# A change to a kernel

A Trainium2 kernel in raw Bass. Each change is traced through the code before it is run; then its result is given, and at the end why.

## The inputs

From the reference program:

~~~python
kernel_name = 'mk_adj_resnorm_d4_adj_r2_c228e2'
~~~

The reference program's inputs, by name, type and shape:

~~~text
x: float32 [4096, 64]
adj: int32 [4096, 4096]
L0_gnn_entity_embs: float32 [4096, 64]
L0_gnn_W: float32 [64, 64]
L0_gnn_a: float32 [128, 1]
L1_gnn_W: float32 [64, 64]
L1_gnn_a: float32 [128, 1]
L2_gnn_a: float32 [128, 1]
L3_gnn_a: float32 [128, 1]
~~~

## The kernel

This version passes the check below.

~~~python
from contextlib import ExitStack
import concourse.bass as bass
from concourse import mybir
ALU = mybir.AluOpType
ACT = mybir.ActivationFunctionType
AX = mybir.AxisListType
F32 = mybir.dt.float32
BF16 = mybir.dt.bfloat16
U8 = mybir.dt.uint8
I32 = mybir.dt.int32
RMAX = bass.bass_isa.ReduceOp.max
P = 128
SLOPE = (0.2, 0.2, 0.01, 0.2)
ELU, NONE, RELU = "elu", "none", "relu"
OUTPUT = (ELU, ELU, NONE, RELU)
EPS = 1e-5
TINY = 1e-38
MAGIC = float(0x5F3759DF)
def build(nc, x, adj, ent, W0, a0, W1, a1, a2, a3, out):
    N, F = x.shape
    NB = N // P
    SB = 4
    NS = NB // SB
    CW = SB * P
    F1 = F + 1
    RING = 4
    CHUNK = 1024
    NCH = N // CHUNK
    LAYERS = 4
    ctx = ExitStack()
    with ctx:
        def sb(name, shape, dt):
            return ctx.enter_context(nc.sbuf_tensor(name, shape, dt))
        def ps(name):
            return ctx.enter_context(nc.psum_tensor(name, [P, 512], F32))
        def sem(name):
            return ctx.enter_context(nc.semaphore(name))
        h = [sb("h0", [P, NB, F1], F32), sb("h1", [P, NB, F1], F32)]
        agg = sb("agg", [P, NB, F1], F32)
        tmp = sb("tmp", [P, NB, F1], F32)
        identf = sb("identf", [P, P], F32)
        identb = sb("identb", [P, P], BF16)
        onesf = sb("onesf", [P, P], F32)
        picks = sb("picks", [65, P], BF16)
        wmat = sb("wmat", [F, 2, F], F32)
        acol = sb("acol", [F, LAYERS, 2], F32)
        arep = sb("arep", [F, P], F32)
        wt = sb("wt", [F, 2, F], F32)
        wrow = sb("wrow", [P, LAYERS, 2, F], F32)
        E = sb("E", [F1, 2, F1], F32)
        colsum = sb("colsum", [F1, P], F32)
        meanrow = sb("meanrow", [P, F1], F32)
        scol = sb("scol", [P, NB], F32)
        dcol = sb("dcol", [P, NB], F32)
        ycol = sb("ycol", [P, NB], F32)
        st = sb("st", [P, 8, NB], F32)
        ext = sb("ext", [P, 4], F32)
        exta = sb("exta", [P, 4], F32)
        drow = sb("drow", [P, N], F32)
        nat = sb("nat", [P, 2, SB, N], BF16)
        junk = sb("junk", [P, CHUNK], BF16)
        rmax = sb("rmax", [P, SB, NCH], F32)
        sm = sb("sm", [P, 8, SB], F32)
        diag = sb("diag", [P, 2, SB, P], F32)
        xrow = sb("xrow", [P, CW], F32)
        s2hi = sb("s2hi", [65, CW], BF16)
        s2r = sb("s2r", [65, CW], F32)
        s2mid = sb("s2mid", [65, CW], BF16)
        s2rows = sb("s2rows", [65, CW], BF16)
        U = sb("U", [P, RING, CW], F32)
        stg = sb("stg", [P, 2, NB, CW], U8)
        numT = sb("numT", [F1, CW], F32)
        Wp = [ps(f"Wp{i}") for i in range(RING)]
        acc = ps("acc")
        rowp = [ps("rowp0"), ps("rowp1")]
        natp = ps("natp")
        maskT = nc.dram_tensor("maskT", [NB, P, N], U8, kind="Internal").ap()
        loaded = sem("loaded")
        consts = sem("consts")
        setup_pe = sem("setup_pe")
        setup_dve = sem("setup_dve")
        setup_act = sem("setup_act")
        hready = sem("hready")
        stored = sem("stored")
        out_ready = sem("out_ready")
        adj_v = adj.rearrange("(p b) j -> b p j", b=NB)
        nat_j = nat[:, :, :, :].rearrange("p h k (j b) -> p h k b j", b=NB)
        drow_b = drow[:, :].rearrange("p (j b) -> p b j", b=NB)
        x_v = x.rearrange("(p b) f -> p b f", b=NB)
        ent_v = ent.rearrange("(p b) f -> p b f", b=NB)
        out_v = out.rearrange("(p b) f -> p b f", b=NB)
        mask_v = maskT.rearrange("b p i -> p b i")
        L = []
        for l in range(LAYERS):
            L.append({n: sem(f"{n}_{l}") for n in (
                "ext_ready", "ext_all", "diag_d", "drow_mm", "drow_ok", "cs_mm", "cs_ok", "mr_mm", "mr_ok",
                "landed0", "landed1", "landed2", "landed3", "landed4", "landed5", "landed6", "landed7",
                "binned", "diag_ok", "rows_mm", "rows_ev", "res_ok", "rows_ok", "turned", "saved",
                "w_full", "u_full", "p_full", "acc_full", "numt_ok", "nat_mm", "agg_ok",
                "elu_in", "elu_out", "layer")})
        block = ctx.enter_context(nc.Block())
        def src(l):
            return 1 if l == 0 else (l + 1) % 2
        def res(l):
            return 0 if l == 0 else (l + 1) % 2
        def dst(l):
            return 0 if l == 0 else l % 2
        @block.sync
        def _(sp):
            sp.dma_start(h[0][:, :, 0:F], x_v).then_inc(loaded, 16)
            sp.dma_start(h[1][:, :, 0:F], ent_v).then_inc(loaded, 16)
            sp.dma_start(wmat[:, 0, :], W0).then_inc(loaded, 16)
            sp.dma_start(wmat[:, 1, :], W1).then_inc(loaded, 16)
            for l, a in enumerate((a0, a1, a2, a3)):
                for t in range(2):
                    sp.dma_start(acol[:, l, t:t + 1], a[F * t:F * t + F, :]).then_inc(loaded, 16)
            for l in range(LAYERS):
                S = L[l]
                with sp.Fori(0, N - 2 * CW + 1, 2 * CW) as i0:
                    for half in range(2):
                        sp.wait_ge(S["saved"], i0 + (half + 1) * CW)
                        sp.dma_start(mask_v[:, :, bass.ds(i0 + half * CW, CW)], stg[:, half]).then_inc(stored, 16)
            sp.wait_ge(L[LAYERS - 1]["layer"], 1)
            sp.dma_start(out_v, h[dst(LAYERS - 1)][:, :, 0:F]).then_inc(out_ready, 16)
            sp.wait_ge(out_ready, 16)
            sp.wait_ge(stored, 16 * NS * LAYERS)
        @block.gpsimd
        def _(pool):
            nc.gpsimd.memset(identf[:], 0.0).then_inc(consts, 1)
            pool.wait_ge(consts, 1)
            nc.gpsimd.affine_select(out=identf[:], in_=identf[:], compare_op=ALU.not_equal, fill=1.0, base=0,
                                    pattern=[[-1, P]], channel_multiplier=1).then_inc(consts, 1)
            for l in range(LAYERS):
                S = L[l]
                def load(s, half):
                    for k in range(SB):
                        pool.dma_start(nat[:, half, k, :], adj_v[s * SB + k]).then_inc(
                            S[f"landed{half * SB + k}"], 16)
                if l:
                    pool.wait_ge(L[l - 1]["layer"], 1)
                load(0, 0)
                pool.wait_ge(S["ext_ready"], 1)
                nc.gpsimd.partition_all_reduce(exta[:, 0:2], ext[:, 0:2], P, RMAX).then_inc(S["ext_all"], 1)
                with pool.Fori(0, NS // 2) as J:
                    pool.wait_ge(S["turned"], J * 2 * NB)
                    load(J * 2 + 1, 1)
                    pool.wait_ge(S["turned"], J * 2 * NB + NB)
                    load((J * 2 + 2) % NS, 0)
        @block.tensor
        def _(pe):
            pe.wait_ge(setup_dve, 1)
            for m in range(2):
                nc.tensor.matmul(rowp[0][0:F, F * m:F * m + F], wmat[:, m, :], identf[0:F, 0:F],
                                 start=True, stop=True).then_inc(setup_pe, 1)
            for l in range(LAYERS):
                for t in range(2):
                    n = 2 * l + t
                    pe.wait_ge(setup_dve, 2 + n)
                    rhs = wt[:, l, :] if l < 2 else identf[0:F, 0:F]
                    nc.tensor.matmul(rowp[1][:, 0:F], arep[:, :], rhs, start=True, stop=True).then_inc(setup_pe, 1)
            for l in range(LAYERS):
                S = L[l]
                V = h[src(l)]
                e = E[:, 1 if l == 1 else 0, :]
                pe.wait_ge(hready, l + 1)
                for b in range(NB):
                    mm = nc.tensor.matmul(natp[0:F1, 0:P], V[:, b, :], onesf[:, :], start=(b == 0), stop=(b == NB - 1))
                mm.then_inc(S["cs_mm"], 1)
                pe.wait_ge(S["cs_ok"], 1)
                nc.tensor.matmul(natp[:, 0:F1], colsum[:, :], e, start=True, stop=True).then_inc(S["mr_mm"], 1)
                for c in range(N // CW):
                    pe.wait_ge(S["diag_d"], c + 1)
                    if c >= 2:
                        pe.wait_ge(S["drow_ok"], c - 1)
                    nc.tensor.matmul(rowp[c % 2][:, :], onesf[:, :], diag[:, c % 2], start=True, stop=True).then_inc(
                        S["drow_mm"], 1)
                with pe.Fori(0, NS // 2) as J:
                    for half in range(2):
                        s = J * 2 + half
                        pe.wait_ge(S["diag_ok"], s + 1)
                        for q in range(2):
                            mm = nc.tensor.matmul(rowp[q][:, :], onesf[:, :], diag[:, q], start=True, stop=True)
                        mm.then_inc(S["rows_mm"], 1)
                        pe.wait_ge(S["binned"], s * SB + SB)
                        for t in range(NB + 3):
                            if t < NB:
                                for k in range(SB):
                                    mm = nc.tensor.matmul(Wp[t % RING][:, P * k:P * k + P], nat_j[:, half, k, t, :],
                                                          identb[:, :], start=(k == 0), stop=True,
                                                          skip_group_check=True)
                                mm.then_inc(S["turned"], 1)
                            if 0 <= t - 1 < NB:
                                if t == 1:
                                    pe.wait_ge(S["rows_ok"], s + 1)
                                pe.wait_ge(S["saved"], (s * NB + t) * (CW // NB))
                                nc.tensor.matmul(Wp[(t - 1) % RING][:, :], picks[:, :], s2rows[:, :], start=False,
                                                 stop=True, skip_group_check=True).then_inc(S["w_full"], 1)
                            if 0 <= t - 3 < NB:
                                b = t - 3
                                pe.wait_ge(S["p_full"], s * NB + b + 1)
                                mm = nc.tensor.matmul(acc[0:F1, :], V[:, b, :], U[:, b % RING, :], start=(b == 0),
                                                      stop=(b == NB - 1))
                        mm.then_inc(S["acc_full"], 1)
                        pe.wait_ge(S["numt_ok"], s + 1)
                        for k in range(SB):
                            mm = nc.tensor.matmul(natp[:, F1 * k:F1 * k + F1], numT[:, P * k:P * k + P], e,
                                                  start=True, stop=True)
                        mm.then_inc(S["nat_mm"], 1)
        @block.scalar
        def _(act):
            for l in range(LAYERS):
                S = L[l]
                act.wait_ge(S["cs_mm"], 1)
                nc.scalar.activation(colsum[:, :], natp[0:F1, 0:P], ACT.Copy).then_inc(S["cs_ok"], 1)
                act.wait_ge(S["mr_mm"], 1)
                nc.scalar.activation(meanrow[:, :], natp[:, 0:F1], ACT.Copy).then_inc(S["mr_ok"], 1)
                for c in range(N // CW):
                    act.wait_ge(S["drow_mm"], c + 1)
                    nc.scalar.activation(drow_b[:, SB * c:SB * c + SB, :],
                                         rowp[c % 2][:, :].rearrange("p (b j) -> p b j", b=SB), ACT.Copy).then_inc(
                        S["drow_ok"], 1)
                with act.Fori(0, NS // 2) as J:
                    for half in range(2):
                        s = J * 2 + half
                        act.wait_ge(stored, 16 * NS * l + 32 * J)
                        act.wait_ge(S["rows_mm"], s + 1)
                        nc.scalar.activation(s2hi[:, :], rowp[0][0:65, :], ACT.Copy).then_inc(S["rows_ev"], 1)
                        nc.scalar.activation(s2rows[0:1, :], rowp[0][0:1, :], ACT.Copy).then_inc(S["rows_ev"], 1)
                        nc.scalar.activation(xrow[:, :], rowp[1][:, :], ACT.Copy).then_inc(S["rows_ev"], 1)
                        for t in range(NB + 2):
                            if t < NB:
                                act.wait_ge(S["turned"], s * NB + t + 1)
                                nc.scalar.activation(stg[:, half, t, :], Wp[t % RING][:, :], ACT.Relu,
                                                     bias=1.0).then_inc(S["saved"], CW // NB)
                            if t >= 2:
                                b = t - 2
                                act.wait_ge(S["u_full"], s * NB + b + 1)
                                nc.scalar.activation(U[:, b % RING, :], U[:, b % RING, :], ACT.Exp,
                                                     bias=dcol[:, b:b + 1]).then_inc(S["p_full"], 1)
                        act.wait_ge(S["acc_full"], s + 1)
                        nc.scalar.activation(numT[:, :], acc[0:F1, :], ACT.Copy).then_inc(S["numt_ok"], 1)
                        act.wait_ge(S["nat_mm"], s + 1)
                        nc.scalar.activation(agg[:, bass.ts(s, SB), :],
                                             natp[:, 0:SB * F1].rearrange("p (k f) -> p k f", k=SB),
                                             ACT.Copy).then_inc(S["agg_ok"], 1)
                if OUTPUT[l] == ELU:
                    act.wait_ge(S["elu_in"], 1)
                    nc.scalar.activation(tmp[:, :, 0:F], tmp[:, :, 0:F], ACT.Exp).then_inc(S["elu_out"], 1)
        @block.vector
        def _(dve):
            v = nc.vector
            def then_drain(_):
                dve.drain()
            def rows_of(col, n):
                return col.unsqueeze(2).to_broadcast([P, n, F])
            def scores(l):
                for t, (node, col) in enumerate(((h[res(l)], scol), (h[src(l)], dcol))):
                    v.tensor_tensor(tmp[:, :, 0:F], node[:, :, 0:F],
                                    wrow[:, l, t, :].unsqueeze(1).to_broadcast([P, NB, F]), ALU.mult)
                    dve.drain()
                    v.tensor_reduce(col[:, :], tmp[:, :, 0:F], AX.X, ALU.add)
                    dve.drain()
                v.tensor_scalar(ycol[:, :], dcol[:, :], -(1.0 - SLOPE[l]), None, ALU.mult)
                v.tensor_reduce(ext[:, 0:1], dcol[:, :], AX.X, ALU.max)
                v.tensor_reduce(ext[:, 1:2], dcol[:, :], AX.X, ALU.min, negate=True)
                dve.drain().then_inc(L[l]["ext_ready"], 1)
            v.memset(onesf[:], 1.0)
            v.memset(picks[:], 0.0)
            v.memset(s2rows[:], 0.0)
            for b in range(2):
                v.memset(h[b][:, :, F:F1], 1.0)
            dve.drain()
            for r in (0, 32, 64):
                v.memset(picks[r:r + 1, :], 1.0)
            dve.wait_ge(consts, 2)
            v.tensor_copy(identb[:], identf[:])
            dve.wait_ge(loaded, 16 * 12)
            for m in range(2):
                v.tensor_copy(E[:, m, :], identf[0:F1, 0:F1])
            dve.drain()
            v.tensor_copy(E[0:F, 1, 0:F], wmat[:, 1, :])
            dve.drain().then_inc(setup_dve, 1)
            dve.wait_ge(setup_pe, 2)
            v.tensor_copy(wt[:, :, :], rowp[0][0:F, 0:2 * F].rearrange("p (m f) -> p m f", m=2))
            for l in range(LAYERS):
                for t in range(2):
                    n = 2 * l + t
                    v.tensor_scalar(arep[:, :], onesf[0:F, :], acol[:, l, t:t + 1], None, ALU.mult)
                    dve.drain().then_inc(setup_dve, 1)
                    dve.wait_ge(setup_pe, 3 + n)
                    v.tensor_copy(wrow[:, l, t, :], rowp[1][:, 0:F])
                    dve.drain()
            scores(0)
            dve.drain().then_inc(hready, 1)
            for l in range(LAYERS):
                S = L[l]
                slope = SLOPE[l]
                for c in range(NB // SB):
                    if c >= 2:
                        dve.wait_ge(S["drow_mm"], c - 1)
                    v.tensor_tensor(diag[:, c % 2], identf[:, :].unsqueeze(1).to_broadcast([P, SB, P]),
                                    dcol[:, SB * c:SB * c + SB].unsqueeze(2).to_broadcast([P, SB, P]),
                                    ALU.mult).then_inc(S["diag_d"], 1)
                dve.wait_ge(S["ext_all"], 1)
                v.tensor_tensor(ext[:, 2:3], exta[:, 0:1], exta[:, 1:2], ALU.add)
                dve.drain()
                v.tensor_scalar(ext[:, 3:4], ext[:, 2:3], -2.0, -256.0, ALU.mult, ALU.add)
                v.tensor_scalar(exta[:, 2:3], exta[:, 1:2], -1.0, None, ALU.mult)
                dve.drain()
                dve.wait_ge(S["drow_ok"], N // CW)
                dve.wait_ge(S["drow_mm"], N // CW)
                def binarise(half, k, turn):
                    dve.wait_ge(S[f"landed{half * SB + k}"], turn)
                    v.tensor_scalar(nat[:, half, k, :], nat[:, half, k, :], 0.0, ext[:, 3:4], ALU.is_le, ALU.mult)
                    dve.drain().then_inc(S["binned"], 1)
                def row_max(half, k, c):
                    dve.drain()
                    v.tensor_tensor_reduce(junk[:, :], nat[:, half, k, CHUNK * c:CHUNK * c + CHUNK],
                                           drow[:, CHUNK * c:CHUNK * c + CHUNK], 1.0, -3.0e38, ALU.add, ALU.max,
                                           rmax[:, k, c:c + 1])
                def row_terms(s):
                    dve.drain()
                    v.tensor_reduce(sm[:, 0, :], rmax[:, :, :], AX.X, ALU.max)
                    dve.drain()
                    v.tensor_scalar(sm[:, 1, :], sm[:, 0, :], exta[:, 2:3], None, ALU.max)
                    dve.drain()
                    sc = scol[:, bass.ts(s, SB)]
                    v.tensor_tensor(sm[:, 2, :], sm[:, 1, :], sc, ALU.add)
                    dve.drain()
                    v.scalar_tensor_tensor(out=sm[:, 3, :], in0=sm[:, 2, :], scalar=slope, in1=sm[:, 2, :],
                                           op0=ALU.mult, op1=ALU.max)
                    dve.drain()
                    v.scalar_tensor_tensor(out=sm[:, 4, :], in0=sc, scalar=slope, in1=sm[:, 3, :],
                                           op0=ALU.mult, op1=ALU.subtract)
                    v.tensor_scalar(sm[:, 5, :], sc, 1.0 - slope, None, ALU.mult)
                    dve.drain()
                    v.tensor_tensor(diag[:, :, :, :].rearrange("p q k j -> p (q k) j"),
                                    identf[:, :].unsqueeze(1).to_broadcast([P, 2 * SB, P]),
                                    sm[:, 4:6, :].rearrange("p q k -> p (q k)").unsqueeze(2).to_broadcast(
                                        [P, 2 * SB, P]), ALU.mult).then_inc(S["diag_ok"], 1)
                for k in range(SB):
                    binarise(0, k, 16)
                    for c in range(NCH):
                        row_max(0, k, c)
                row_terms(0)
                with dve.Fori(0, NS // 2) as J:
                    for half in range(2):
                        s = J * 2 + half
                        dve.wait_ge(S["rows_ev"], 3 * s + 3)
                        v.tensor_tensor(s2r[:, :], rowp[0][0:65, :], s2hi[:, :], ALU.subtract)
                        dve.drain()
                        v.tensor_copy(s2mid[:, :], s2r[:, :])
                        dve.drain()
                        v.tensor_copy(s2rows[32:33, :], s2mid[32:33, :])
                        v.tensor_tensor(s2rows[64:65, :], s2r[64:65, :], s2mid[64:65, :], ALU.subtract)
                        dve.drain().then_inc(S["rows_ok"], 1)
                        for t in range(NB):
                            dve.wait_ge(S["w_full"], s * NB + t + 1)
                            v.scalar_tensor_tensor(out=U[:, t % RING, :], in0=xrow[:, :], scalar=ycol[:, t:t + 1],
                                                   in1=Wp[t % RING][:, :], op0=ALU.max,
                                                   op1=ALU.add).then_inc(S["u_full"], 1)
                            if t % 8 == 0:
                                binarise(1 - half, t // 8, 16 * J + (16 if half == 0 else 32))
                            if t % 2 == 1:
                                row_max(1 - half, t // 8, t % 8 // 2)
                        row_terms((s + 1) % NS)
                dve.wait_ge(S["agg_ok"], NS)
                dve.wait_ge(S["mr_ok"], 1)
                den = agg[:, :, F:F1].rearrange("p b o -> p (b o)")
                v.tensor_scalar(st[:, 0, :], den, 0.0, None, ALU.is_le)
                dve.drain()
                v.tensor_tensor(tmp[:, :, :], st[:, 0, :].unsqueeze(2).to_broadcast([P, NB, F1]),
                                meanrow[:, :].unsqueeze(1).to_broadcast([P, NB, F1]), ALU.mult)
                dve.drain()
                v.tensor_tensor(agg[:, :, :], agg[:, :, :], tmp[:, :, :], ALU.add)
                dve.drain()
                v.reciprocal(st[:, 1, :], den)
                dve.drain()
                A = agg[:, :, 0:F]
                Z = tmp[:, :, 0:F]
                H = h[res(l)][:, :, 0:F]
                v.tensor_tensor(A, A, rows_of(st[:, 1, :], NB), ALU.mult)
                dve.drain()
                if l == 0:
                    v.tensor_tensor(A, A, H, ALU.add)
                    dve.drain()
                if OUTPUT[l] == ELU:
                    v.tensor_scalar(Z, A, 0.0, None, ALU.min)
                    dve.drain().then_inc(S["elu_in"], 1)
                    dve.wait_ge(S["elu_out"], 1)
                    v.scalar_tensor_tensor(out=A, in0=A, scalar=0.0, in1=Z, op0=ALU.max, op1=ALU.add)
                    dve.drain()
                    v.scalar_tensor_tensor(out=A, in0=A, scalar=-1.0, in1=H, op0=ALU.add, op1=ALU.add)
                elif OUTPUT[l] == RELU:
                    v.scalar_tensor_tensor(out=A, in0=A, scalar=0.0, in1=H, op0=ALU.max, op1=ALU.add)
                else:
                    v.tensor_tensor(A, A, H, ALU.add)
                dve.drain()
                v.tensor_reduce(st[:, 2, :], A, AX.X, ALU.add)
                dve.drain()
                v.tensor_scalar(st[:, 3, :], st[:, 2, :], 1.0 / F, None, ALU.mult)
                dve.drain()
                v.tensor_tensor(A, A, rows_of(st[:, 3, :], NB), ALU.subtract)
                dve.drain()
                v.tensor_tensor(Z, A, A, ALU.mult)
                dve.drain()
                v.tensor_reduce(st[:, 4, :], Z, AX.X, ALU.add)
                dve.drain()
                v.tensor_scalar(st[:, 5, :], st[:, 4, :], 1.0 / F, EPS, ALU.mult, ALU.add)
                dve.drain()
                v.tensor_scalar(st[:, 6, :].bitcast(I32), st[:, 5, :].bitcast(I32), 1, None,
                                ALU.logical_shift_right)
                dve.drain()
                v.tensor_scalar(st[:, 7, :].bitcast(I32), st[:, 6, :].bitcast(I32), -1.0, MAGIC, ALU.mult, ALU.add)
                dve.drain()
                for _ in range(4):
                    v.tensor_tensor(st[:, 6, :], st[:, 7, :], st[:, 7, :], ALU.mult)
                    dve.drain()
                    v.scalar_tensor_tensor(out=st[:, 6, :], in0=st[:, 6, :], scalar=-0.5, in1=st[:, 5, :],
                                           op0=ALU.mult, op1=ALU.mult)
                    dve.drain()
                    v.scalar_tensor_tensor(out=st[:, 7, :], in0=st[:, 6, :], scalar=1.5, in1=st[:, 7, :],
                                           op0=ALU.add, op1=ALU.mult)
                    dve.drain()
                v.tensor_tensor(h[dst(l)][:, :, 0:F], A, rows_of(st[:, 7, :], NB), ALU.mult)
                dve.drain().then_inc(S["layer"], 1)
                if l + 1 < LAYERS:
                    scores(l + 1)
                    dve.drain().then_inc(hready, 1)
_INS = ["x", "adj", "L0_gnn_entity_embs", "L0_gnn_W", "L0_gnn_a", "L1_gnn_W", "L1_gnn_a", "L2_gnn_a", "L3_gnn_a"]
def kernel(**inputs):
    import numpy as _np
    import concourse.bacc as _bacc
    from concourse import mybir as _mybir
    from concourse.bass_utils import run_bass_kernel_spmd as _run
    nc = _bacc.Bacc("TRN2", target_bir_lowering=False, num_devices=1)
    arrays, args = {}, []
    for name in _INS:
        a = _np.ascontiguousarray(inputs[name])
        arrays[f"in_{name}_dram"] = a
        args.append(nc.dram_tensor(f"in_{name}_dram", a.shape, _mybir.dt.from_np(a.dtype), kind="ExternalInput").ap())
    shape = inputs["x"].shape
    res = nc.dram_tensor("out_dram", shape, _mybir.dt.float32, kind="ExternalOutput").ap()
    build(nc, *args, res)
    r = _run(nc, [arrays], core_ids=[0])
    return r.results[0]["out_dram"]
~~~

## The check

Each version is built for the chip and then run in the instruction-level simulator with its race detector on. The run must end, and the outputs must be finite and agree with the reference within bounds. A version can fail by a data race, a semaphore race, a deadlock, NaN or inf, wrong values, a read of memory that it has not written, or a refusal by the build. The simulator fills memory that was never written with NaN and refuses most reads of bytes that still belong to an earlier tile. The race detector takes semaphore waits and drains, with what follows from them, as order. Queue order serves between TensorE's matmuls and transposes, except in the row-tile case below; on another engine it does not order a compute instruction's write after an earlier compute instruction's read, whatever the distance. It also counts as data races, when nothing orders them, two engines on one PSUM bank and 32-partition quadrant, reads included; two matmuls from different row tiles of one tiling mode into one bank and quadrant; and two Pool instructions in which different Q7 cores both read or both write the same 16 partitions, the cores being counted from each operand's start partition. A wait on an engine's compute instruction covers its earlier compute instructions. Most reads of SBUF or PSUM bytes last written under another tensor's name are refused, padding included.

## Change 1, to the kernel above

~~~diff
--- before.py
+++ after.py
@@ -81,7 +81,7 @@
         setup_dve = sem("setup_dve")
         setup_act = sem("setup_act")
         hready = sem("hready")
-        stored = sem("stored")
+        stored = [sem("stored0"), sem("stored1")]
         out_ready = sem("out_ready")
         adj_v = adj.rearrange("(p b) j -> b p j", b=NB)
         nat_j = nat[:, :, :, :].rearrange("p h k (j b) -> p h k b j", b=NB)
@@ -114,16 +114,20 @@
             for l, a in enumerate((a0, a1, a2, a3)):
                 for t in range(2):
                     sp.dma_start(acol[:, l, t:t + 1], a[F * t:F * t + F, :]).then_inc(loaded, 16)
+            for half in range(2):
+                sp.sem_inc(stored[half], 16)
             for l in range(LAYERS):
                 S = L[l]
                 with sp.Fori(0, N - 2 * CW + 1, 2 * CW) as i0:
                     for half in range(2):
                         sp.wait_ge(S["saved"], i0 + (half + 1) * CW)
-                        sp.dma_start(mask_v[:, :, bass.ds(i0 + half * CW, CW)], stg[:, half]).then_inc(stored, 16)
+                        sp.dma_start(mask_v[:, :, bass.ds(i0 + half * CW, CW)], stg[:, half]).then_inc(
+                            stored[half], 16)
             sp.wait_ge(L[LAYERS - 1]["layer"], 1)
             sp.dma_start(out_v, h[dst(LAYERS - 1)][:, :, 0:F]).then_inc(out_ready, 16)
             sp.wait_ge(out_ready, 16)
-            sp.wait_ge(stored, 16 * NS * LAYERS)
+            for half in range(2):
+                sp.wait_ge(stored[half], 16 + 16 * NS // 2 * LAYERS)
         @block.gpsimd
         def _(pool):
             nc.gpsimd.memset(identf[:], 0.0).then_inc(consts, 1)
@@ -142,9 +146,9 @@
                 pool.wait_ge(S["ext_ready"], 1)
                 nc.gpsimd.partition_all_reduce(exta[:, 0:2], ext[:, 0:2], P, RMAX).then_inc(S["ext_all"], 1)
                 with pool.Fori(0, NS // 2) as J:
-                    pool.wait_ge(S["turned"], J * 2 * NB)
+                    pool.wait_ge(S["turned"], J * 2 * NB + NB)
                     load(J * 2 + 1, 1)
-                    pool.wait_ge(S["turned"], J * 2 * NB + NB)
+                    pool.wait_ge(S["turned"], J * 2 * NB + 2 * NB)
                     load((J * 2 + 2) % NS, 0)
         @block.tensor
         def _(pe):
@@ -163,6 +167,7 @@
                 V = h[src(l)]
                 e = E[:, 1 if l == 1 else 0, :]
                 pe.wait_ge(hready, l + 1)
+                pe.sem_inc(S["turned"], NB)
                 for b in range(NB):
                     mm = nc.tensor.matmul(natp[0:F1, 0:P], V[:, b, :], onesf[:, :], start=(b == 0), stop=(b == NB - 1))
                 mm.then_inc(S["cs_mm"], 1)
@@ -222,14 +227,14 @@
                 with act.Fori(0, NS // 2) as J:
                     for half in range(2):
                         s = J * 2 + half
-                        act.wait_ge(stored, 16 * NS * l + 32 * J)
+                        act.wait_ge(stored[half], 16 * NS // 2 * l + 16 * J + 16)
                         act.wait_ge(S["rows_mm"], s + 1)
                         nc.scalar.activation(s2hi[:, :], rowp[0][0:65, :], ACT.Copy).then_inc(S["rows_ev"], 1)
                         nc.scalar.activation(s2rows[0:1, :], rowp[0][0:1, :], ACT.Copy).then_inc(S["rows_ev"], 1)
                         nc.scalar.activation(xrow[:, :], rowp[1][:, :], ACT.Copy).then_inc(S["rows_ev"], 1)
                         for t in range(NB + 2):
                             if t < NB:
-                                act.wait_ge(S["turned"], s * NB + t + 1)
+                                act.wait_ge(S["turned"], s * NB + t + 1 + NB)
                                 nc.scalar.activation(stg[:, half, t, :], Wp[t % RING][:, :], ACT.Relu,
                                                      bias=1.0).then_inc(S["saved"], CW // NB)
                             if t >= 2:
~~~

### Trace

1. The diff, in order. N=4096, NB=32, SB=4, NS=8, CW=512 and CW//NB=16; `binarise(1 - half, t // 8, ...)` with four k values agrees with NB=32.
 - `stored` becomes two semaphores, one per half of `stg`.
 - The sync engine gets `sp.sem_inc(stored[half], 16)` for both halves before the layer loop, and each mask DMA increments its own half's semaphore.
 - The last wait becomes one per half, 16 + 16*NS//2*LAYERS.
 - The two Pool waits on `turned` each rise by NB.
 - The tensor engine gets `pe.sem_inc(S["turned"], NB)` after its `hready` wait.
 - The Activation wait on `stored` becomes per half, at 16*NS//2*l + 16*J + 16.
 - The Activation wait on `turned` rises by NB.
 No tile, PSUM bank or shape changes.

2. Semaphore count and names. Per layer: nine up to `mr_ok`, eight `landed`, eight from `binned` to `saved`, seven to `agg_ok`, three more, giving 35, so 140 for four layers. The globals were eight and are now nine, giving 149. That is below the 256 on the core, of which some are reserved, so there is likely room. Uses of `stored` are the seed, the mask DMA, the final wait and the Activation wait; all four are indexed now, so no list reaches an instruction.

3. Values of `stored[half]`. The seed gives 16. Each layer has NS//2=4 trips, and each trip issues one DMA per half with +16. Before the `stg[half]` write of layer l, trip J, the DMAs of that half already due number 4l+J, so the value is 16+64l+16J. The wait evaluates as (16*8//2)*l + 16J + 16, which is the same.
 - l=0, J=0: 16, met by the seed alone.
 - l=0, J=1: 32, the seed plus the J=0 DMA.
 - l=1, J=0: 80, the seed plus four DMAs.
 - l=3, J=3: 16+192+48=256, fifteen DMAs.
 - Final wait: 16+64*4=272, sixteen DMAs.
 Every threshold equals the full count.

4. Can two DMAs on one half's semaphore be in flight together and fill a threshold with partial engine counts? The DMA for trip J+1 is issued after `sp.wait_ge(S["saved"], i0 + (half + 1) * CW)`. With i0=1024(J+1), half 0 needs 1024(J+1)+512, which is 16 for each of 32 tiles in s=2J+2. Those tiles are written after the Activation wait that requires the trip-J DMA complete. So one DMA per semaphore is outstanding. Across halves two may run together, but their semaphores differ. The partial-increment hazard the Trainium skill describes for two DMAs sharing one semaphore does not arise.

5. Can the seed race with a DMA increment or a wait? The seed is issued on the sync queue ahead of every mask DMA. The first such DMA also needs `saved` at 512, which needs Activation to pass its wait at 16, which only the seed can meet. So the seed precedes the DMA by that chain. The same holds for half 1 with `saved` at 1024. The Trainium skill says a DMA semaphore "must be 0 at first DMA use"; here it is 16. The increments only add, and the consumers count the 16 in, so the arithmetic stands; whether the builder enforces that rule is not shown in the code.

6. Did the old combined wait order anything else? At half 0 of trip J it required both halves of trip J-1. What needs protection is `stg[half]` being reused while its DMA still reads, and `maskT` columns being rewritten by the next layer. Half 0 always writes columns i0..i0+511 and half 1 the next 512, so the same columns recur only through the same half. Layer 1, half 1, trip 0 is gated by `stored[1]` at 80, which includes layer 0's half-1 DMA to columns 512..1023. Closed by `act.wait_ge(stored[half], ...)`, taken before the `saved` increments that release the DMA.

7. Values of `turned`. Each layer has its own semaphore, so no residue carries over. The seed gives 32, and afterwards each tile adds 1: 32+32s+t+1 after tile t of step s.
 - Activation, s=0, t=0: wait 33, the seed plus the first tile group.
 - s=3, t=10: 96+10+1+32=139, correct.
 - s=7, t=31: 224+32+32=288, the final value.
 - Pool, J=0: first wait 32, the seed; then 64, all of s=0.
 - Pool, J=2: 160, s up to 3 done; then 192, s=4 done.
 - Pool, J=3: 224 and 256, s=5 and s=6.
 These match the old conditions shifted by 32.

8. Could Activation meet 33 without the first group? The increment by 32 comes once, and tile groups add one each, so 33 needs both. Order between the seed and the first `turned` increment: between them the tensor engine waits on `cs_ok`, `diag_d`, `drow_ok`, `diag_ok` and `binned`, and `cs_ok` itself follows a later instruction of that engine. The seed is therefore settled before any tile increments. That a `sem_inc` by itself says nothing about completion of earlier matmuls matters only if a consumer takes it as such.

9. The consumer of the bare seed is Pool's `load(1, 1)` at 32. It overwrites `nat` half 1. The last users of half 1 are in the previous layer: transposes of s=7 and `row_max` on half 1. Pool already passed `pool.wait_ge(L[l - 1]["layer"], 1)`, which comes after `agg_ok` and those DVE drains. At l=0 there are no users. So the load needs nothing from the seed.

10. Does the seed create a cycle? Pool now needs `hready` at l+1 before that load. `hready` comes from DVE after `scores(l)`, which waits on nothing of Pool's loop. `load(0, 0)` and the `ext_all` reduction are issued before it. DVE needs `landed4` only inside its J loop, later than `hready`. No loop of waits closes.

11. Legality of the added instructions. `sem_inc` touches no memory. An increment of 32 on a compute semaphore is larger than the 1 the Trainium skill names for compute, but `saved` already uses 16 per Activation instruction. The three edited wait expressions remain linear in J.

12. Forecast. The riskiest places are the seeding of a DMA semaphore and the split of the combined `stored` wait. The second is closed by `act.wait_ge(stored[half], 16 * NS // 2 * l + 16 * J + 16)`, since each half guards exactly its own `stg` half and its own `maskT` columns. Every producer and consumer of both semaphores is offset alike. No fault is found; the version should pass, with a small remainder for a builder or detector rule on a semaphore raised both by an engine and by DMA.

Verdict before the run: it passes the check (chance of passing: 88 in 100).

### Result

The version passed the check.

## Why change 1 passed

A near version failed with a semaphore race:

~~~text
SemaphoreRace: Activation (I-9060) waits for semaphore $106 stored >= 48, which can be met by SP (I-73) (incremented it to 48) and also by SP (I-77) (incremented it to 64): on hardware the wait may pass after either.
~~~

From that version to this one:

~~~diff
--- before.py
+++ after.py
@@ -82,5 +82,5 @@
         setup_act = sem("setup_act")
         hready = sem("hready")
-        stored = sem("stored")
+        stored = [sem("stored0"), sem("stored1")]
         out_ready = sem("out_ready")
         adj_v = adj.rearrange("(p b) j -> b p j", b=NB)
@@ -115,5 +115,6 @@
                 for t in range(2):
                     sp.dma_start(acol[:, l, t:t + 1], a[F * t:F * t + F, :]).then_inc(loaded, 16)
-            sp.sem_inc(stored, 32)
+            for half in range(2):
+                sp.sem_inc(stored[half], 16)
             for l in range(LAYERS):
                 S = L[l]
@@ -121,9 +122,11 @@
                     for half in range(2):
                         sp.wait_ge(S["saved"], i0 + (half + 1) * CW)
-                        sp.dma_start(mask_v[:, :, bass.ds(i0 + half * CW, CW)], stg[:, half]).then_inc(stored, 16)
+                        sp.dma_start(mask_v[:, :, bass.ds(i0 + half * CW, CW)], stg[:, half]).then_inc(
+                            stored[half], 16)
             sp.wait_ge(L[LAYERS - 1]["layer"], 1)
             sp.dma_start(out_v, h[dst(LAYERS - 1)][:, :, 0:F]).then_inc(out_ready, 16)
             sp.wait_ge(out_ready, 16)
-            sp.wait_ge(stored, 32 + 16 * NS * LAYERS)
+            for half in range(2):
+                sp.wait_ge(stored[half], 16 + 16 * NS // 2 * LAYERS)
         @block.gpsimd
         def _(pool):
@@ -225,5 +228,5 @@
                     for half in range(2):
                         s = J * 2 + half
-                        act.wait_ge(stored, 16 * NS * l + 16 * half + 32 * J + 16)
+                        act.wait_ge(stored[half], 16 * NS // 2 * l + 16 * J + 16)
                         act.wait_ge(S["rows_mm"], s + 1)
                         nc.scalar.activation(s2hi[:, :], rowp[0][0:65, :], ACT.Copy).then_inc(S["rows_ev"], 1)
~~~

The most fragile point is the Activation wait that guards reuse of `stg[:, half]`. Each half now has its own semaphore, and the wait is `act.wait_ge(stored[half], 16 * NS // 2 * l + 16 * J + 16)`. The next DMA of a half needs `saved` counts that Activation makes only after that wait, so one DMA per semaphore is outstanding and each threshold needs its full 16.

The near version kept one semaphore seeded with 32 and waited for `16 * NS * l + 16 * half + 32 * J + 16`. That is 48 at l=0, J=1, half 0. By then `saved` has also released the half-1 DMA of trip 0. The message says 48 can be met by I-73 (to 48) or I-77 (to 64); these are likely the two halves' mask DMAs of trip 0, whose completions nothing orders. The deciding rule comes from the message and from the Trainium skill's page on DMA: two DMAs in flight on one semaphore can fill a threshold before the earlier has landed.

The original kernel also shared `stored`, but its wait `16 * NS * l + 32 * J` needed everything issued when it is first tested at half 0; at half 1 it had already been passed.

The trace in hindsight. The forecast was right. Step 4 decided it: one outstanding DMA per semaphore, tied to the skill's hazard of two DMAs sharing one. Step 6 covered what the old combined wait protected.

Step 11 is false in one count: "The three edited wait expressions remain linear in J" should be four, two on Pool and two on Activation.

The other recounted numbers hold: 149 semaphores, 80, 256, 272, 139 and 288.

The pass settles, for the builder and simulator and for the sync queue's DMAs used here, the doubts about a semaphore raised by both an engine and DMA and about the increment of 32. It does not settle the skill's words that a DMA semaphore must be 0 at first DMA use; a chip was not run.

To carry over. When a wait on a semaphore shared by several DMAs is narrowed to cover only the earlier one, check whether a later DMA whose increments are not ordered after the counted ones may already be in flight. If it may, the threshold can be met by the wrong DMA's increments, and a semaphore per buffer slot keeps each threshold equal to all that was issued.
